# A change to a kernel

A Trainium2 kernel in raw Bass. Each change is traced through the code before it is run; then its result is given, and at the end why.

## The inputs

From the reference program:

~~~python
kernel_name = 'mk_xattn_ffn_d1_seqx_r4_ad5c67'
~~~

The reference program's inputs, by name, type and shape:

~~~text
x: float32 [16, 256, 256]
ctx_1024: float32 [16, 256, 256]
L0_xattn_Wq: float32 [256, 256]
L0_xattn_bq: float32 [256]
L0_xattn_Wk: float32 [256, 256]
L0_xattn_bk: float32 [256]
L0_xattn_Wv: float32 [256, 256]
L0_xattn_bv: float32 [256]
L0_xattn_Wo: float32 [256, 256]
L0_xattn_bo: float32 [256]
L0_ffn_clip_x: float32 [1]
L0_ffn_clip_down: float32 [1]
L0_ffn_w_gate: float32 [704, 256]
L0_ffn_w_up: float32 [704, 256]
L0_ffn_w_down: float32 [256, 704]
~~~

## The kernel

This version passes the check below. Parts that the changes do not touch are left out, as marked.

~~~python
from contextlib import ExitStack
import concourse.bass as bass
from concourse import mybir
FP32, BF16 = mybir.dt.float32, mybir.dt.bfloat16
ACT, ALU, AX = mybir.ActivationFunctionType, mybir.AluOpType, mybir.AxisListType
RMAX = bass.bass_isa.ReduceOp.max
P = 128
NB, N, C = 16, 256, 256
H, D = 16, 16
I = 704
IB = (I + P - 1) // P
IP = IB * P
I_LAST = I - (IB - 1) * P
KC = C // P
NT = N // P
W = NT * C
TOK = NB * N
CH = 512
NCH = TOK // CH
HALF = H // 2
SPLIT_ROWS = 6 * D
SCORE_ROWS = SPLIT_ROWS + 2
PT_RING = 8
PV_SLOTS = (5, 10, 14)
MT0_SLOT = 10
EPS = 1e-5
QMAX = 127.0
MAGIC = 12582912.0
STEPS = NB + 5
LOOP_FROM, LOOP_TO = 5, NB - 1
class Batch:
    def __init__(self, i, off):
        self.i, self.off = i, off
        self.parity = off % 2
        self.active = i is not None or 0 <= off < NB
    def num(self, per, k=0):
        return per * self.off + k if self.i is None else self.i * (2 * per) + (per * self.off + k)
    def turn(self, per, k=0):
        return per * (self.off // 2) + k if self.i is None else self.i * per + (per * (self.off // 2) + k)
def wait(eng, sem, value):
    if isinstance(value, int) and value <= 0:
        return
    eng.wait_ge(sem, value)
def run_steps(eng, step):
    for s in range(-1, LOOP_FROM):
        step(None, s)
    with eng.Fori(LOOP_FROM // 2, LOOP_TO // 2) as i:
        step(i, 1)
        step(i, 2)
    for s in range(LOOP_TO, STEPS):
        step(None, s)
def stages(i, s):
    return [Batch(i, s - lag) for lag in range(-1, 6)]
def build(nc, x, ctxt, wq, bq, wk, bk, wv, bv, wo, bo, clip_x, clip_down, w_gate, w_up, w_down, out):
    es = ExitStack()
    with es:
        def sb(name, shape, dt):
            return es.enter_context(nc.sbuf_tensor(name, shape, dt))
        def sem(name):
            return es.enter_context(nc.semaphore(name))
        arena = sb("arena", [P, IB * TOK], FP32)
        h_all = arena[:, :].rearrange("p (b t) -> p b t", b=IB)
        cursor = [0]
        def carve(words):
            a = arena[:, cursor[0]:cursor[0] + words]
            cursor[0] += words
            assert cursor[0] <= IB * TOK
            return a
        def heads(a):
            return a.bitcast(BF16).rearrange("p (h t) -> p h t", h=H)
        def tiles(a, n=NT):
            return a.rearrange("p (t c) -> p t c", t=n)
        QS = [heads(carve(H * N // 2)) for _ in range(2)]
        KS = [heads(carve(H * N // 2)) for _ in range(2)]
        PT = [carve(NT * N) for _ in range(PT_RING)]
        VP = [carve(NT * H * 32).rearrange("p (t h e) -> p t h e", t=NT, h=H) for _ in range(2)]
# ... lines 77 to 90 left out
        x2 = sb("x2", [P, NB * W], FP32)
        yT = sb("yT", [P, KC * TOK], FP32)
        yT_v = yT[:, :].rearrange("p (k t) -> p k t", k=KC)
        at = [0]
        def stage(words):
            a = yT[:, at[0]:at[0] + words]
            at[0] += words
            assert at[0] <= KC * TOK
            return a
# ... lines 100 to 106 left out
        WT = sb("WT", [P, 4, KC, C], FP32)
        gu_int = [sb(f"gu_int{n}", [P, KC, IP], BF16) for n in range(2)]
        d_int = sb("d_int", [P, IB, C], BF16)
# ... lines 110 to 129 left out
        out_row = sb("out_row", [P, NT * C], FP32)
        gu_scale = sb("gu_scale", [P, 2 * IB], FP32)
# ... lines 132 to 144 left out
        h_max = sb("h_max", [P, NCH * IB], FP32)
        g_col = [sb(f"g_col{n}", [P, 1], FP32) for n in range(2)]
        g_max = [sb(f"g_max{n}", [P, 1], FP32) for n in range(2)]
        a_scale = [sb(f"a_scale{n}", [P, 1], FP32) for n in range(2)]
        a_inv = [sb(f"a_inv{n}", [P, 1], FP32) for n in range(2)]
        y_t = sb("y_t", [P, KC * CH], FP32)
        y_u = sb("y_u", [P, KC * CH], BF16)
        y_q = [sb(f"y_q{n}", [P, KC, CH], BF16) for n in range(2)]
        silu_sb = sb("silu_sb", [P, 2 * CH], FP32)
        silu = [silu_sb[:, n * CH:n * CH + CH] for n in range(2)]
        at[0] = 0
        h_t = stage(IB * CH)
        h_u = stage(IB * CH // 2).bitcast(BF16)
        h_q = [stage(IB * CH // 2).bitcast(BF16).rearrange("p (b t) -> p b t", b=IB) for _ in range(2)]
        o_sb = [y_t[:, :], silu_sb[:, :]]
        bank = [es.enter_context(nc.psum_tensor(f"bank{n}", [P, 512], FP32)) for n in range(8)]
        S, ST, PV, M = bank[0:2], bank[2:4], bank[4:6], bank[6:8]
        q_dram = nc.dram_tensor("q_parts", [P, NB, 3, KC, N], BF16, kind="Internal").ap()
        k_dram = nc.dram_tensor("k_parts", [P, NB, 3, KC, N], BF16, kind="Internal").ap()
        x_v = x.rearrange("b (t p) c -> p b t c", p=P)
        c_v = ctxt.rearrange("b (t p) c -> p b t c", p=P)
        out_v = out.rearrange("b (t p) c -> p (b t) c", p=P)
        attn_w_loaded, ffn_w_loaded, consts_loaded = sem("attn_w_loaded"), sem("ffn_w_loaded"), sem("consts_loaded")
        zeroed, idents_ready, clip_exp = sem("zeroed"), sem("idents_ready"), sem("clip_exp")
# ... lines 169 to 187 left out
        oTt_done, rec_done, on_done = sem("oTt_done"), sem("rec_done"), sem("on_done")
        att_done, att_evac, wo_done, x2_done = sem("att_done"), sem("att_evac"), sem("wo_done"), sem("x2_done")
        ln2_raw, ln2_mv, ln2_var, ln2_rstd = sem("ln2_raw"), sem("ln2_mv"), sem("ln2_var"), sem("ln2_rstd")
        y_done, y_maxed, yT_done, yT_evac = sem("y_done"), sem("y_maxed"), sem("yT_done"), sem("yT_evac")
        col_ready, all_reduced, scale_ready = sem("col_ready"), sem("all_reduced"), sem("scale_ready")
        yt_ready, yu_ready, yq_ready = sem("yt_ready"), sem("yu_ready"), sem("yq_ready")
        gu_done, silu_done, h_done, h_maxed = sem("gu_done"), sem("silu_done"), sem("h_done"), sem("h_maxed")
        ht_ready, hu_ready, hq_ready = sem("ht_ready"), sem("hu_ready"), sem("hq_ready")
        down_done, scaled_done, added_done = sem("down_done"), sem("scaled_done"), sem("added_done")
        out_written = [sem(f"out_written{n}") for n in range(2)]
        W_NAMES = [wq, wk, wv, wo]
        block = es.enter_context(nc.Block())
        @block.sync
        def _(sp):
            for w, dst in zip(W_NAMES, nat):
                sp.dma_start(dst, w.rearrange("(m p) c -> p m c", p=P)).then_inc(attn_w_loaded, 16)
            def load_x(b):
                wait(sp, xhat_done, b.num(1, -1))
                wait(sp, xb_done, b.num(1, -1))
                sp.dma_start(x_sb[b.parity], x_v[:, bass.ds(b.num(1), 1), :, :].rearrange("p o t c -> p (o t) c"))\
                    .then_inc(x_loaded[b.parity], 16)
            def load_c(b):
                wait(sp, cT_done, b.num(1, -1))
                sp.dma_start(c_sb[b.parity], c_v[:, bass.ds(b.num(1), 1), :, :].rearrange("p o t c -> p (o t) c"))\
                    .then_inc(c_loaded[b.parity], 16)
            sp.dma_start(bq_c[:, :], bq.rearrange("(m p) -> p m", p=P), allow_slow_non_contiguous=True).then_inc(consts_loaded, 16)
            sp.dma_start(bk_c[:, :], bk.rearrange("(m p) -> p m", p=P), allow_slow_non_contiguous=True).then_inc(consts_loaded, 16)
            sp.dma_start(bv_r[:, :], bv.partition_broadcast(P)).then_inc(consts_loaded, 16)
            sp.dma_start(bo_r[:, :], bo.partition_broadcast(P)).then_inc(consts_loaded, 16)
# ... lines 217 to 223 left out
            def load_stack(b, half):
                placed = stack_loaded[b.parity][half]
                hs = slice(HALF * half, HALF * half + HALF)
                for dst, src, rows in ((QS, q_dram, ((0, 0), (1, 0), (2, 0), (3, 1), (4, 1), (5, 2))),
                                       (KS, k_dram, ((0, 0), (1, 1), (2, 2), (3, 0), (4, 1), (5, 0)))):
                    for r, part in rows:
                        sp.dma_start(dst[b.parity][D * r:D * r + D, hs, :],
                                     src[:, bass.ds(b.num(1), 1), part, half, :]
                                     .rearrange("(h d) o t -> d (h o) t", d=D)).then_inc(placed, 16)
            def parts_written(b):
                wait(sp, qk_written, b.num(32, 32))
            def place_max(b, half, loads_next=None):
                wait(sp, m_evac, b.num(2, half + 1))
                hs = slice(HALF * half, HALF * half + HALF)
                for part in range(2):
                    r = SPLIT_ROWS + part
                    if part and loads_next:
                        parts_written(loads_next)
                    sp.dma_start(QS[b.parity][r:r + 1, hs, :],
                                 m_row[b.parity][half][HALF * part:HALF * part + HALF, :])\
                        .then_inc(m_placed[b.parity][half], 16)
            def step(i, s):
                N_, A, L, B, C_, _, _ = stages(i, s)
# ... lines 247 to 262 left out
                if A.active:
                    wait(sp, k_split, A.num(1, 1))
                    sp.dma_start(k_dram[:, bass.ds(A.num(1), 1), :, :, :].rearrange("p o r m t -> p (o r) (m t)"), k_p)\
                        .then_inc(qk_written, 16)
                if L.active:
                    wait(sp, st_done, L.num(H, -H))
                    load_stack(L, 1)
            run_steps(sp, step)
            def write_out(i, u):
                c = Batch(i, u)
                wait(sp, added_done, c.num(1, 1))
                sp.dma_start(out_v[:, bass.ds(c.num(4), 4), :], o_sb[u % 2].rearrange("p (t c) -> p t c", t=4))\
                    .then_inc(out_written[u % 2], 16)
            with sp.Fori(0, NCH // 2) as i:
                write_out(i, 0)
                write_out(i, 1)
            for n in range(2):
                sp.wait_ge(out_written[n], 16 * NCH // 2)
        @block.gpsimd
        def _(pool):
            pool.memset(magic[:, :], MAGIC)
            pool.memset(minus_half[:, :], -0.5)
            pool.memset(eps[:, :], EPS)
            pool.memset(zeros[:, :, :], 0.0)
# ... lines 287 to 295 left out
            def split_max(b, half):
                pool.wait_ge(max_done, b.num(H, HALF * half + HALF))
                wait(pool, mT_done, b.num(2, half - 1))
                m = m_neg[b.parity][:, :, HALF * half:HALF * half + HALF]
                pool.tensor_tensor(m_hl[half][:, :, 0:HALF], m, zeros[:, :, :], ALU.add).then_inc(m_hi, 1)
                pool.wait_ge(m_hi, b.num(2, half + 1))
                pool.tensor_tensor(m_hl[half][:, :, HALF:H], m, m_hl[half][:, :, 0:HALF], ALU.subtract)\
                    .then_inc(m_split, 1)
            def rstd(b, mv_done, mv, ve, var_done, out_, last_use, done):
                wait(pool, mv_done, b.num(1, 1))
                pool.tensor_tensor(ve[:, :], mv[:, :, 1], eps[:, :], ALU.add).then_inc(var_done, 1)
                pool.wait_ge(var_done, b.num(1, 1))
                wait(pool, last_use, b.num(1))
                pool.tensor_tensor(out_[:, :], ve[:, :], minus_half[:, :], ALU.pow).then_inc(done, 1)
            def split3(b, evac, f, parts, part_done, split_done):
                pool.wait_ge(evac, b.num(1, 1))
                pool.tensor_tensor(rest, f, parts[:, 0, :], ALU.subtract)
                pool.tensor_tensor(parts[:, 1, :], f, parts[:, 0, :], ALU.subtract).then_inc(part_done, 1)
                pool.wait_ge(part_done, b.num(1, 1))
                pool.tensor_tensor(parts[:, 2, :], rest, parts[:, 1, :], ALU.subtract).then_inc(split_done, 1)
                pool.wait_ge(split_done, b.num(1, 1))
            def step(i, s):
                N_, A, L, B, C_, D_, E = stages(i, s)
# ... lines 319 to 332 left out
                if N_.active:
                    if i is None and s == -1:
                        pool.wait_ge(consts_loaded, 96)
                    pool.wait_ge(x_loaded[N_.parity], N_.turn(16, 16))
                    pool.tensor_tensor(x2[:, bass.ds(N_.num(W), W)].rearrange("p (t c) -> p t c", t=NT), x_sb[N_.parity],
                                       bo_r[:, :].unsqueeze(1).broadcast_to([P, NT, C]), ALU.add).then_inc(xb_done, 1)
                    rstd(N_, ln1_mv, mv1, ve1, ln1_var, rstd1, xhat_done, ln1_rstd)
                if A.active:
                    split3(A, k_evac, k_f, k_p, k_part, k_split)
                if D_.active:
                    rstd(D_, ln2_mv, mv2, ve2, ln2_var, rstd2, y_done, ln2_rstd)
            run_steps(pool, step)
            for n in range(2):
                pool.wait_ge(col_ready, n + 1)
                pool.partition_all_reduce(g_max[n][:, :], g_col[n][:, :], P, RMAX).then_inc(all_reduced, 1)
            def add_residual(i, u):
                c = Batch(i, u)
                pool.wait_ge(scaled_done, c.num(2, 2))
                pool.tensor_tensor(o_sb[u % 2], o_sb[u % 2], x2[:, bass.ds(c.num(2 * W), 2 * W)], ALU.add)\
                    .then_inc(added_done, 1)
            with pool.Fori(0, NCH // 2) as i:
                add_residual(i, 0)
                add_residual(i, 1)
        @block.scalar
        def _(act):
            def evac_weights(w):
                act.wait_ge(wt_transposed, w + 1)
                nc.scalar.activation(WT[:, w, :, :].rearrange("p k c -> p (k c)"), bank[w][:, :], ACT.Copy)\
                    .then_inc(wt_copied, 1)
            for w in range(4):
                evac_weights(w)
            act.wait_ge(consts_loaded, 96)
            nc.scalar.activation(clip_e[:, :], clips[:, :], ACT.Exp, scale=-1.0).then_inc(clip_exp, 1)
            nc.scalar.activation(bq4[:, :], bq_c[:, :], ACT.Copy, scale=0.25).then_inc(bq_ready, 1)
            act.wait_ge(bq_ready, 1)
            def round_weights(n):
                blocks = IB if n < 2 else KC
                src = gu_nat[n] if n < 2 else d_nat
                dst = quant[n].rearrange("p (m c) -> p m c", m=blocks)
                act.wait_ge(w_inv_ready, n + 1)
                for b in range(blocks):
                    k = n * IB + b
                    last = nc.scalar.activation(dst[:, b, :], src[:, b, :], ACT.Identity, scale=w_inv[:, k:k + 1],
                                                bias=magic[:, :])
                last.then_inc(w_rounded, 1)
            def evac_ints():
                act.wait_ge(int_transposed, 1)
                for n in range(2):
                    for k in range(KC):
                        nc.scalar.activation(gu_int[n][:, k, :], bank[2 * n + k][:, :].bitcast(BF16)[:, 0:IP], ACT.Copy)
                for k in range(2):
                    nc.scalar.activation(d_int[:, 3 * k:3 * k + 3, :].rearrange("p b c -> p (b c)"),
                                         bank[4 + k][:, :].bitcast(BF16)[:, 0:3 * C], ACT.Copy)
                act.wait_ge(d_row_done, 1)
                nc.scalar.activation(d_row[:, :], M[0][:, 0:C], ACT.Copy).then_inc(int_copied, 1)
            def evac_max(b, half, at_):
                act.wait_ge(mT_done, b.num(2, half + 1))
                wait(act, m_placed[b.parity][half], b.turn(32))
                src = at_[:, :].bitcast(BF16)
                nc.scalar.activation(m_row[b.parity][half][:, :], src[0:H, 0:N], ACT.Copy).then_inc(m_evac, 1)
            def evac_o(b, half):
                act.wait_ge(pv_done, b.num(4, 2 * half + 2))
                wait(act, oTt_done, b.num(2))
                nc.scalar.activation(oT[:, 2 * half:2 * half + 2, :].rearrange("p g t -> p (g t)"), PV[half][:, :], ACT.Copy)\
                    .then_inc(oT_evac, 1)
            def evac_qk(b, done, src, dst, parts, last_use, scale, bias, evac):
                act.wait_ge(done, b.num(1, 1))
                wait(act, last_use, b.num(1))
                wait(act, qk_written, b.num(32))
                for to in (dst, parts[:, 0, :]):
                    for m in range(KC):
                        last = nc.scalar.activation(to[:, m * N:m * N + N], src[:, m * N:m * N + N], ACT.Identity,
                                                    scale=scale, bias=bias[:, m:m + 1])
                last.then_inc(evac, 1)
            def step(i, s):
                N_, A, L, B, C_, D_, E = stages(i, s)
                for h in range(H):
# ... lines 410 to 413 left out
                    if h == 0 and A.active:
                        act.wait_ge(cT_done, A.num(1, 1))
                        wait(act, v_done, A.num(1))
                        nc.scalar.activation(cT.rearrange("p k t -> p (k t)"), M[1][:, :], ACT.Copy).then_inc(cT_evac, 1)
                    if h == 2 and D_.active:
                        evac_o(D_, 1)
# ... lines 420 to 425 left out
                    if h == 7 and D_.active:
                        act.wait_ge(att_done, D_.num(1, 1))
                        wait(act, wo_done, D_.num(1))
                        nc.scalar.activation(attT.rearrange("p k t -> p (k t)"), M[1][:, :], ACT.Copy).then_inc(att_evac, 1)
                    if h == 11 and C_.active:
                        evac_o(C_, 0)
                    if h == MT0_SLOT and B.active:
                        evac_max(B, 0, M[0])
                    if h == 14 and A.active:
                        act.wait_ge(v_done, A.num(1, 1))
                        wait(act, vp_done, A.num(1, -1))
                        nc.scalar.activation(v_sb[A.parity], M[0][:, :], ACT.Copy).then_inc(v_evac, 1)
                    if h == 12 and E.active:
                        act.wait_ge(yT_done, E.num(1, 1))
                        nc.scalar.activation(yT_v[:, :, bass.ds(E.num(N), N)],
                                             M[1][:, :].rearrange("p (k t) -> p k t", k=KC), ACT.Copy).then_inc(yT_evac, 1)
                if i is None and s == 0:
                    for n in range(3):
# ... lines 444 to 447 left out
            act.wait_ge(scale_ready, 1)
            act.wait_ge(yT_evac, NB)
            def quant_y(c):
                wait(act, yu_ready, c.num(1))
                nc.scalar.activation(y_t[:, :].rearrange("p (k t) -> p k t", k=KC), yT_v[:, :, bass.ds(c.num(CH), CH)],
                                     ACT.Identity, scale=a_inv[0][:, :], bias=magic[:, :]).then_inc(yt_ready, 1)
            def gate_chunk(i, u, more):
                c = Batch(i, u)
                if more:
                    quant_y(Batch(i, u + 1))
                for b in range(IB):
                    n = IB * (u % 2) + b
                    act.wait_ge(gu_done, c.num(IB, b + 1))
                    wait(act, h_done, c.num(IB, b - 1))
                    nc.scalar.activation(silu[n % 2], bank[2 * (n % 4)][:, :], ACT.Silu,
                                         scale=gu_scale[:, b:b + 1]).then_inc(silu_done, 1)
            quant_y(Batch(None, 0))
            gate_chunk(None, 0, True)
            gate_chunk(None, 1, True)
            with act.Fori(1, NCH // 2 - 1) as i:
                gate_chunk(i, 0, True)
                gate_chunk(i, 1, True)
            gate_chunk(None, NCH - 2, True)
            gate_chunk(None, NCH - 1, False)
            act.wait_ge(scale_ready, 2)
            act.wait_ge(h_done, NCH * IB)
            act.wait_ge(gu_done, NCH * IB)
            def quant_h(i, u):
                c = Batch(i, u)
                wait(act, hu_ready, c.num(1))
                nc.scalar.activation(h_t.rearrange("p (b t) -> p b t", b=IB), h_all[:, :, bass.ds(c.num(CH), CH)],
                                     ACT.Identity, scale=a_inv[1][:, :], bias=magic[:, :]).then_inc(ht_ready, 1)
            quant_h(None, 0)
            quant_h(None, 1)
            with act.Fori(1, NCH // 2) as i:
                quant_h(i, 0)
                quant_h(i, 1)
        @block.vector
        def _(dve):
            own = [0]
            def own_step(ins):
                own[0] += 1
                ins.then_inc(vec_step, 1)
                dve.wait_ge(vec_step, own[0])
# ... lines 492 to 516 left out
            def weight_ints():
                for n in range(3):
                    dve.wait_ge(w_rounded, n + 1)
                    nc.vector.tensor_scalar(n_int[n], quant[n], MAGIC, QMAX, ALU.subtract, ALU.min).then_inc(int_ready, 1)
            def stats(src, raw, raw_done):
                for t in range(NT):
                    last = nc.vector.bn_stats(raw[:, t, :], src[:, t, :])
                last.then_inc(raw_done, 1)
            def aggregate(raw, mv, mv_done):
                for t in range(NT):
                    last = nc.vector.bn_aggr(mv[:, t, :], raw[:, t, :])
                last.then_inc(mv_done, 1)
            def normalise(dst, src, mv, rs):
                for t in range(NT):
                    last = nc.vector.tensor_scalar(dst[:, t, :], src[:, t, :], mv[:, t, 0:1], rs[:, t:t + 1],
                                                   ALU.subtract, ALU.mult)
                return last
            def step(i, s):
                N_, A, L, B, C_, D_, E = stages(i, s)
# ... lines 536 to 538 left out
                for h in range(H):
                    if h == 7 and N_.active:
                        dve.wait_ge(x_loaded[N_.parity], N_.turn(16, 16))
                    if h == 8 and N_.active:
                        dve.wait_ge(ln1_raw, N_.num(1, 1))
# ... lines 544 to 547 left out
                    if B.active:
# ... lines 549 to 551 left out
                        nc.vector.tensor_reduce(m_neg[B.parity][:, :, h], S[h % 2][:, :].rearrange("p (t k) -> p t k", t=NT),
                                                AX.X, ALU.max, negate=True).then_inc(max_done, 1)
                    if h == 0 and A.active:
                        dve.wait_ge(xT_done, A.num(1, 1))
# ... lines 556 to 571 left out
                    if h == 10 and D_.active:
                        dve.wait_ge(wo_done, D_.num(1, 1))
                        dve.wait_ge(xb_done, D_.num(1, 1))
                        nc.vector.tensor_tensor(x2_b, M[1][:, :], x2_b, ALU.add).then_inc(x2_done, 1)
                    if h == 11 and D_.active:
                        stats(x2_t, raw2, ln2_raw)
                    if h == 12 and D_.active:
                        aggregate(raw2, mv2, ln2_mv)
                    if h == 13 and N_.active:
                        dve.wait_ge(ln1_rstd, N_.num(1, 1))
                        wait(dve, xT_done, N_.num(1))
                        normalise(xhat, x_sb[N_.parity], mv1, rstd1).then_inc(xhat_done, 1)
                    if h == 2 and E.active:
                        dve.wait_ge(ln2_rstd, E.num(1, 1))
# ... lines 586 to 589 left out
                    if h == 4 and E.active:
                        dve.wait_ge(y_done, E.num(1, 1))
                        nc.vector.tensor_reduce(y_max[:, bass.ds(E.num(1), 1)], y_sb.rearrange("p t c -> p (t c)"), AX.X,
                                                ALU.max, apply_absolute_value=True).then_inc(y_maxed, 1)
                if i is None and s == -1:
                    weight_scales()
# ... lines 596 to 598 left out
            def activation_scale(n, col_src):
                nc.vector.tensor_reduce(g_col[n][:, :], col_src, AX.X, ALU.max).then_inc(col_ready, 1)
                dve.wait_ge(all_reduced, n + 1)
                own_step(nc.vector.tensor_scalar(a_scale[n][:, :], g_max[n][:, :], clip_s[:, n:n + 1], 1.0 / QMAX,
                                                 ALU.mult, ALU.mult))
            dve.wait_ge(y_maxed, NB)
            activation_scale(0, y_max[:, :])
            nc.vector.tensor_scalar(gu_scale[:, :], w_scale[:, 0:2 * IB], a_scale[0][:, :], None, ALU.mult)
            nc.vector.reciprocal(a_inv[0][:, :], a_scale[0][:, :]).then_inc(scale_ready, 1)
            def quant_y(c):
                wait(dve, yq_ready, c.num(1))
                dve.wait_ge(yt_ready, c.num(1, 1))
                nc.vector.tensor_scalar(y_u[:, :], y_t[:, :], MAGIC, QMAX, ALU.subtract, ALU.min).then_inc(yu_ready, 1)
                dve.wait_ge(yu_ready, c.num(1, 1))
                wait(dve, gu_done, c.num(IB, -IB))
                nc.vector.tensor_scalar(y_q[c.parity][:, :, :].rearrange("p k t -> p (k t)"), y_u[:, :], -QMAX - 1.0, None,
                                        ALU.max).then_inc(yq_ready, 1)
            def gate_chunk(i, u, more):
                c = Batch(i, u)
                if more:
                    quant_y(Batch(i, u + 1))
                for b in range(IB):
                    n = IB * (u % 2) + b
                    h = h_all[:, b, bass.ds(c.num(CH), CH)]
                    dve.wait_ge(silu_done, c.num(IB, b + 1))
                    nc.vector.scalar_tensor_tensor(h, bank[2 * (n % 4) + 1][:, :], gu_scale[:, IB + b:IB + b + 1],
                                                   silu[n % 2], ALU.mult, ALU.mult).then_inc(h_done, 1)
                    dve.wait_ge(h_done, c.num(IB, b + 1))
                    nc.vector.tensor_reduce(h_max[:, bass.ds(c.num(IB, b), 1)], h, AX.X, ALU.max,
                                            apply_absolute_value=True).then_inc(h_maxed, 1)
            quant_y(Batch(None, 0))
            gate_chunk(None, 0, True)
            gate_chunk(None, 1, True)
            with dve.Fori(1, NCH // 2 - 1) as i:
                gate_chunk(i, 0, True)
                gate_chunk(i, 1, True)
            gate_chunk(None, NCH - 2, True)
            gate_chunk(None, NCH - 1, False)
            dve.wait_ge(h_maxed, NCH * IB)
            activation_scale(1, h_max[:, :])
            for t in range(NT):
                nc.vector.tensor_scalar(out_row[:, t * C:t * C + C], d_row[:, :], a_scale[1][:, :], None, ALU.mult)
            own_step(nc.vector.reciprocal(a_inv[1][:, :], a_scale[1][:, :]))
            nc.vector.tensor_copy(clip_e[:, 0:1], a_inv[1][:, :]).then_inc(scale_ready, 1)
            def quant_h(i, u):
                c = Batch(i, u)
                wait(dve, hq_ready, c.num(1))
                dve.wait_ge(ht_ready, c.num(1, 1))
                nc.vector.tensor_scalar(h_u, h_t, MAGIC, QMAX, ALU.subtract, ALU.min).then_inc(hu_ready, 1)
                dve.wait_ge(hu_ready, c.num(1, 1))
                wait(dve, down_done, c.num(2, -2))
                nc.vector.tensor_scalar(h_q[u % 2].rearrange("p b t -> p (b t)"), h_u, -QMAX - 1.0, None, ALU.max)\
                    .then_inc(hq_ready, 1)
            def scale_out(i, u):
                c = Batch(i, u)
                for j in range(2):
                    dve.wait_ge(down_done, c.num(2, j + 1))
                    if j == 0:
                        wait(dve, out_written[u % 2], c.turn(16))
                    nc.vector.tensor_tensor(o_sb[u % 2][:, j * W:j * W + W], bank[2 * (u % 2) + j][:, :], out_row[:, :],
                                            ALU.mult).then_inc(scaled_done, 1)
            quant_h(None, 0)
            quant_h(None, 1)
            scale_out(None, 0)
            quant_h(None, 2)
            scale_out(None, 1)
            quant_h(None, 3)
            with dve.Fori(2, NCH // 2) as i:
                scale_out(i, -2)
                quant_h(i, 0)
                scale_out(i, -1)
                quant_h(i, 1)
            scale_out(None, NCH - 2)
            scale_out(None, NCH - 1)
        @block.tensor
        def _(pe):
            pe.wait_ge(idents_ready, 2)
            pe.wait_ge(attn_w_loaded, 64)
            for w in range(4):
                for m in range(KC):
# ... lines 679 to 704 left out
            def transposes(dst, src):
                for t in range(NT):
                    for k in range(KC):
                        last = nc.tensor.transpose(dst[:, k * N + t * P:k * N + t * P + P], src[:, t, k * P:k * P + P],
                                                   ident[:, :])
                return last
            def project(dst, w, src, m):
                for k in range(KC):
                    last = nc.tensor.matmul(dst[:, m * N:m * N + N], WT[:, w, k, m * P:m * P + P], src[:, k, :],
                                            start=(k == 0), stop=(k == KC - 1))
                return last
            def project_tokens(dst, w, src, t):
                for k in range(KC):
                    last = nc.tensor.matmul(dst[:, t * C:t * C + C], src[:, k, t * P:t * P + P], WT[:, w, k, :],
                                            start=(k == 0), stop=(k == KC - 1))
                return last
# ... lines 721 to 734 left out
            def transpose_max(b, half, to):
                pe.wait_ge(m_split, b.num(2, half + 1))
                dst = to[:, :].bitcast(BF16)
                for t in range(NT):
                    last = nc.tensor.transpose(dst[0:H, t * P:t * P + P], m_hl[half][:, t, :], ident16[:, :])
                last.then_inc(mT_done, 1)
            def step(i, s):
                N_, A, L, B, C_, D_, E = stages(i, s)
                for h in range(H):
                    if B.active:
                        if h % HALF == 0:
                            pe.wait_ge(stack_loaded[B.parity][h // HALF], B.turn(192, 192))
                        wait(pe, max_done, B.num(H, h - 1))
                        q, k = QS[B.parity], KS[B.parity]
# ... lines 749 to 752 left out
                    if C_.active:
                        if h % HALF == 0:
                            pe.wait_ge(m_placed[C_.parity][h // HALF], C_.turn(32, 32))
                        wait(pe, exp_done, C_.num(H, h - 1))
                        q, k = QS[C_.parity], KS[C_.parity]
# ... lines 758 to 761 left out
                    if h == 0 and A.active:
                        pe.wait_ge(xhat_done, A.num(1, 1))
                        wait(pe, v_evac, A.num(1))
                        transposes(M[0], xhat).then_inc(xT_done, 1)
                        pe.wait_ge(c_loaded[A.parity], A.turn(16, 16))
                        wait(pe, cT_evac, A.num(1))
                        wait(pe, yT_evac, A.num(1, -5))
                        wait(pe, x2_done, A.num(1, -4))
                        if C_.active:
                            wait(pe, m_evac, C_.num(2))
                        transposes(M[1], c_sb[A.parity]).then_inc(cT_done, 1)
                    if h == 1 and D_.active:
                        pv_group(D_, 3)
# ... lines 775 to 835 left out
            run_steps(pe, step)
            pe.wait_ge(yT_evac, NB)
            def gate_chunk(i, u):
                c = Batch(i, u)
                pe.wait_ge(yq_ready, c.num(1, 1))
                for b in range(IB):
                    n = IB * (u % 2) + b
                    wait(pe, h_done, c.num(IB, b - 3))
                    for g in range(2):
                        for k in range(KC):
                            last = nc.tensor.matmul(bank[2 * (n % 4) + g][:, :], gu_int[g][:, k, b * P:b * P + P],
                                                    y_q[u % 2][:, k, :], start=(k == 0), stop=(k == KC - 1))
                    last.then_inc(gu_done, 1)
            gate_chunk(None, 0)
            gate_chunk(None, 1)
            with pe.Fori(1, NCH // 2) as i:
                gate_chunk(i, 0)
                gate_chunk(i, 1)
            pe.wait_ge(h_done, NCH * IB)
            def down_chunk(i, u):
                c = Batch(i, u)
                pe.wait_ge(hq_ready, c.num(1, 1))
                for j in range(2):
                    wait(pe, scaled_done, c.num(2, j - 3))
                    for t in range(2):
                        for b in range(IB):
                            o = (2 * j + t) * P
                            last = nc.tensor.matmul(bank[2 * (u % 2) + j][:, t * C:t * C + C], h_q[u % 2][:, b, o:o + P],
                                                    d_int[:, b, :], start=(b == 0), stop=(b == IB - 1))
                    last.then_inc(down_done, 1)
            down_chunk(None, 0)
            down_chunk(None, 1)
            with pe.Fori(1, NCH // 2) as i:
                down_chunk(i, 0)
                down_chunk(i, 1)
_INS = ["x", "ctx_1024", "L0_xattn_Wq", "L0_xattn_bq", "L0_xattn_Wk", "L0_xattn_bk", "L0_xattn_Wv", "L0_xattn_bv",
        "L0_xattn_Wo", "L0_xattn_bo", "L0_ffn_clip_x", "L0_ffn_clip_down", "L0_ffn_w_gate", "L0_ffn_w_up",
        "L0_ffn_w_down"]
def kernel(**inputs):
    import numpy as _np
    import concourse.bacc as _bacc
    from concourse import mybir as _mybir
    from concourse.bass_utils import run_bass_kernel_spmd as _run
    nc = _bacc.Bacc("TRN2", target_bir_lowering=False, num_devices=1)
    arrays, args = {}, []
    for name in _INS:
        a = _np.ascontiguousarray(inputs[name])
        arrays[f"in_{name}"] = a
        args.append(nc.dram_tensor(f"in_{name}", a.shape, _mybir.dt.from_np(a.dtype), kind="ExternalInput").ap())
    args.append(nc.dram_tensor("out_0", (NB, N, C), _mybir.dt.float32, kind="ExternalOutput").ap())
# ... lines 886 to 889 left out
~~~

## The check

Each version is built for the chip and then run in the instruction-level simulator with its race detector on. The run must end, and the outputs must be finite and agree with the reference within bounds. A version can fail by a data race, a semaphore race, a deadlock, NaN or inf, wrong values, a read of memory that it has not written, or a refusal by the build. The simulator fills memory that was never written with NaN and refuses most reads of bytes that still belong to an earlier tile.

## Change 1, to the kernel above

~~~diff
--- before.py
+++ after.py
@@ -17,6 +17,7 @@
 TOK = NB * N
 CH = 512
 NCH = TOK // CH
+UNROLL = 4
 HALF = H // 2
 SPLIT_ROWS = 6 * D
 SCORE_ROWS = SPLIT_ROWS + 2
@@ -29,14 +30,15 @@
 STEPS = NB + 5
 LOOP_FROM, LOOP_TO = 5, NB - 1
 class Batch:
-    def __init__(self, i, off):
-        self.i, self.off = i, off
-        self.parity = off % 2
+    def __init__(self, i, off, steps=2):
+        self.i, self.off, self.steps = i, off, steps
+        self.parity = off % steps
         self.active = i is not None or 0 <= off < NB
     def num(self, per, k=0):
-        return per * self.off + k if self.i is None else self.i * (2 * per) + (per * self.off + k)
+        return per * self.off + k if self.i is None else self.i * (self.steps * per) + (per * self.off + k)
     def turn(self, per, k=0):
-        return per * (self.off // 2) + k if self.i is None else self.i * per + (per * (self.off // 2) + k)
+        before = per * (self.off // self.steps) + k
+        return before if self.i is None else self.i * per + before
 def wait(eng, sem, value):
     if isinstance(value, int) and value <= 0:
         return
@@ -153,10 +155,10 @@
         silu_sb = sb("silu_sb", [P, 2 * CH], FP32)
         silu = [silu_sb[:, n * CH:n * CH + CH] for n in range(2)]
         at[0] = 0
-        h_t = stage(IB * CH)
-        h_u = stage(IB * CH // 2).bitcast(BF16)
-        h_q = [stage(IB * CH // 2).bitcast(BF16).rearrange("p (b t) -> p b t", b=IB) for _ in range(2)]
-        o_sb = [y_t[:, :], silu_sb[:, :]]
+        h_t = [stage(IB * N) for _ in range(2)]
+        h_u = [stage(IB * N // 2).bitcast(BF16) for _ in range(2)]
+        h_q = [stage(IB * N // 2).bitcast(BF16).rearrange("p (b t) -> p b t", b=IB) for _ in range(2)]
+        o_sb = [y_t[:, 0:W], y_t[:, W:2 * W], silu_sb[:, 0:W], silu_sb[:, W:2 * W]]
         bank = [es.enter_context(nc.psum_tensor(f"bank{n}", [P, 512], FP32)) for n in range(8)]
         S, ST, PV, M = bank[0:2], bank[2:4], bank[4:6], bank[6:8]
         q_dram = nc.dram_tensor("q_parts", [P, NB, 3, KC, N], BF16, kind="Internal").ap()
@@ -191,10 +193,10 @@
         y_done, y_maxed, yT_done, yT_evac = sem("y_done"), sem("y_maxed"), sem("yT_done"), sem("yT_evac")
         col_ready, all_reduced, scale_ready = sem("col_ready"), sem("all_reduced"), sem("scale_ready")
         yt_ready, yu_ready, yq_ready = sem("yt_ready"), sem("yu_ready"), sem("yq_ready")
-        gu_done, silu_done, h_done, h_maxed = sem("gu_done"), sem("silu_done"), sem("h_done"), sem("h_maxed")
+        gu_done, silu_done, h_done = sem("gu_done"), sem("silu_done"), sem("h_done")
         ht_ready, hu_ready, hq_ready = sem("ht_ready"), sem("hu_ready"), sem("hq_ready")
         down_done, scaled_done, added_done = sem("down_done"), sem("scaled_done"), sem("added_done")
-        out_written = [sem(f"out_written{n}") for n in range(2)]
+        out_written = [sem(f"out_written{n}") for n in range(UNROLL)]
         W_NAMES = [wq, wk, wv, wo]
         block = es.enter_context(nc.Block())
         @block.sync
@@ -268,16 +270,13 @@
                     wait(sp, st_done, L.num(H, -H))
                     load_stack(L, 1)
             run_steps(sp, step)
-            def write_out(i, u):
-                c = Batch(i, u)
-                wait(sp, added_done, c.num(1, 1))
-                sp.dma_start(out_v[:, bass.ds(c.num(4), 4), :], o_sb[u % 2].rearrange("p (t c) -> p t c", t=4))\
-                    .then_inc(out_written[u % 2], 16)
-            with sp.Fori(0, NCH // 2) as i:
-                write_out(i, 0)
-                write_out(i, 1)
-            for n in range(2):
-                sp.wait_ge(out_written[n], 16 * NCH // 2)
+            with sp.Fori(0, NB // UNROLL) as i:
+                for u in range(UNROLL):
+                    b = Batch(i, u, UNROLL)
+                    wait(sp, added_done, b.num(1, 1))
+                    sp.dma_start(out_v[:, bass.ds(b.num(NT), NT), :], tiles(o_sb[u])).then_inc(out_written[u], 16)
+            for n in range(UNROLL):
+                sp.wait_ge(out_written[n], 16 * NB // UNROLL)
         @block.gpsimd
         def _(pool):
             pool.memset(magic[:, :], MAGIC)
@@ -342,17 +341,16 @@
                 if D_.active:
                     rstd(D_, ln2_mv, mv2, ve2, ln2_var, rstd2, y_done, ln2_rstd)
             run_steps(pool, step)
-            for n in range(2):
+            def reduce_partitions(n):
                 pool.wait_ge(col_ready, n + 1)
                 pool.partition_all_reduce(g_max[n][:, :], g_col[n][:, :], P, RMAX).then_inc(all_reduced, 1)
-            def add_residual(i, u):
-                c = Batch(i, u)
-                pool.wait_ge(scaled_done, c.num(2, 2))
-                pool.tensor_tensor(o_sb[u % 2], o_sb[u % 2], x2[:, bass.ds(c.num(2 * W), 2 * W)], ALU.add)\
-                    .then_inc(added_done, 1)
-            with pool.Fori(0, NCH // 2) as i:
-                add_residual(i, 0)
-                add_residual(i, 1)
+            reduce_partitions(0)
+            reduce_partitions(1)
+            with pool.Fori(0, NB // UNROLL) as i:
+                for u in range(UNROLL):
+                    b = Batch(i, u, UNROLL)
+                    pool.wait_ge(scaled_done, b.num(1, 1))
+                    pool.tensor_tensor(o_sb[u], o_sb[u], x2[:, bass.ds(b.num(W), W)], ALU.add).then_inc(added_done, 1)
         @block.scalar
         def _(act):
             def evac_weights(w):
@@ -473,15 +471,15 @@
             act.wait_ge(h_done, NCH * IB)
             act.wait_ge(gu_done, NCH * IB)
             def quant_h(i, u):
-                c = Batch(i, u)
-                wait(act, hu_ready, c.num(1))
-                nc.scalar.activation(h_t.rearrange("p (b t) -> p b t", b=IB), h_all[:, :, bass.ds(c.num(CH), CH)],
+                b = Batch(i, u, UNROLL)
+                wait(act, hu_ready, b.num(1, -1))
+                nc.scalar.activation(h_t[u % 2].rearrange("p (b t) -> p b t", b=IB), h_all[:, :, bass.ds(b.num(N), N)],
                                      ACT.Identity, scale=a_inv[1][:, :], bias=magic[:, :]).then_inc(ht_ready, 1)
-            quant_h(None, 0)
-            quant_h(None, 1)
-            with act.Fori(1, NCH // 2) as i:
-                quant_h(i, 0)
-                quant_h(i, 1)
+            for u in range(UNROLL):
+                quant_h(None, u)
+            with act.Fori(1, NB // UNROLL) as i:
+                for u in range(UNROLL):
+                    quant_h(i, u)
         @block.vector
         def _(dve):
             own = [0]
@@ -621,11 +619,9 @@
                     n = IB * (u % 2) + b
                     h = h_all[:, b, bass.ds(c.num(CH), CH)]
                     dve.wait_ge(silu_done, c.num(IB, b + 1))
-                    nc.vector.scalar_tensor_tensor(h, bank[2 * (n % 4) + 1][:, :], gu_scale[:, IB + b:IB + b + 1],
-                                                   silu[n % 2], ALU.mult, ALU.mult).then_inc(h_done, 1)
-                    dve.wait_ge(h_done, c.num(IB, b + 1))
-                    nc.vector.tensor_reduce(h_max[:, bass.ds(c.num(IB, b), 1)], h, AX.X, ALU.max,
-                                            apply_absolute_value=True).then_inc(h_maxed, 1)
+                    nc.vector.tensor_tensor_reduce(h, bank[2 * (n % 4) + 1][:, :], silu[n % 2],
+                                                   gu_scale[:, IB + b:IB + b + 1], 0.0, ALU.mult, ALU.abs_max,
+                                                   h_max[:, bass.ds(c.num(IB, b), 1)]).then_inc(h_done, 1)
             quant_y(Batch(None, 0))
             gate_chunk(None, 0, True)
             gate_chunk(None, 1, True)
@@ -634,42 +630,36 @@
                 gate_chunk(i, 1, True)
             gate_chunk(None, NCH - 2, True)
             gate_chunk(None, NCH - 1, False)
-            dve.wait_ge(h_maxed, NCH * IB)
+            dve.wait_ge(h_done, NCH * IB)
             activation_scale(1, h_max[:, :])
             for t in range(NT):
                 nc.vector.tensor_scalar(out_row[:, t * C:t * C + C], d_row[:, :], a_scale[1][:, :], None, ALU.mult)
             own_step(nc.vector.reciprocal(a_inv[1][:, :], a_scale[1][:, :]))
             nc.vector.tensor_copy(clip_e[:, 0:1], a_inv[1][:, :]).then_inc(scale_ready, 1)
-            def quant_h(i, u):
-                c = Batch(i, u)
-                wait(dve, hq_ready, c.num(1))
-                dve.wait_ge(ht_ready, c.num(1, 1))
-                nc.vector.tensor_scalar(h_u, h_t, MAGIC, QMAX, ALU.subtract, ALU.min).then_inc(hu_ready, 1)
-                dve.wait_ge(hu_ready, c.num(1, 1))
-                wait(dve, down_done, c.num(2, -2))
-                nc.vector.tensor_scalar(h_q[u % 2].rearrange("p b t -> p (b t)"), h_u, -QMAX - 1.0, None, ALU.max)\
-                    .then_inc(hq_ready, 1)
-            def scale_out(i, u):
-                c = Batch(i, u)
-                for j in range(2):
-                    dve.wait_ge(down_done, c.num(2, j + 1))
-                    if j == 0:
-                        wait(dve, out_written[u % 2], c.turn(16))
-                    nc.vector.tensor_tensor(o_sb[u % 2][:, j * W:j * W + W], bank[2 * (u % 2) + j][:, :], out_row[:, :],
-                                            ALU.mult).then_inc(scaled_done, 1)
-            quant_h(None, 0)
-            quant_h(None, 1)
-            scale_out(None, 0)
-            quant_h(None, 2)
-            scale_out(None, 1)
-            quant_h(None, 3)
-            with dve.Fori(2, NCH // 2) as i:
-                scale_out(i, -2)
-                quant_h(i, 0)
-                scale_out(i, -1)
-                quant_h(i, 1)
-            scale_out(None, NCH - 2)
-            scale_out(None, NCH - 1)
+            def down_step(i, u):
+                first, second, scaled = [Batch(i, u + lead, UNROLL) for lead in (1, 0, -2)]
+                if first.active:
+                    wait(dve, hq_ready, first.num(1, -1))
+                    dve.wait_ge(ht_ready, first.num(1, 1))
+                    nc.vector.tensor_scalar(h_u[first.off % 2], h_t[first.off % 2], MAGIC, QMAX, ALU.subtract, ALU.min)\
+                        .then_inc(hu_ready, 1)
+                if second.active:
+                    dve.wait_ge(hu_ready, second.num(1, 1))
+                    wait(dve, down_done, second.num(1, -1))
+                    nc.vector.tensor_scalar(h_q[second.off % 2].rearrange("p b t -> p (b t)"), h_u[second.off % 2],
+                                            -QMAX - 1.0, None, ALU.max).then_inc(hq_ready, 1)
+                if scaled.active:
+                    n = scaled.parity
+                    dve.wait_ge(down_done, scaled.num(1, 1))
+                    wait(dve, out_written[n], scaled.turn(16))
+                    nc.vector.tensor_tensor(o_sb[n], bank[n][:, :], out_row[:, :], ALU.mult).then_inc(scaled_done, 1)
+            for u in range(-1, UNROLL):
+                down_step(None, u)
+            with dve.Fori(1, NB // UNROLL - 1) as i:
+                for u in range(UNROLL):
+                    down_step(i, u)
+            for u in range(NB - UNROLL, NB + 2):
+                down_step(None, u)
         @block.tensor
         def _(pe):
             pe.wait_ge(idents_ready, 2)
@@ -852,22 +842,20 @@
                 gate_chunk(i, 0)
                 gate_chunk(i, 1)
             pe.wait_ge(h_done, NCH * IB)
-            def down_chunk(i, u):
-                c = Batch(i, u)
-                pe.wait_ge(hq_ready, c.num(1, 1))
-                for j in range(2):
-                    wait(pe, scaled_done, c.num(2, j - 3))
-                    for t in range(2):
-                        for b in range(IB):
-                            o = (2 * j + t) * P
-                            last = nc.tensor.matmul(bank[2 * (u % 2) + j][:, t * C:t * C + C], h_q[u % 2][:, b, o:o + P],
-                                                    d_int[:, b, :], start=(b == 0), stop=(b == IB - 1))
-                    last.then_inc(down_done, 1)
-            down_chunk(None, 0)
-            down_chunk(None, 1)
-            with pe.Fori(1, NCH // 2) as i:
-                down_chunk(i, 0)
-                down_chunk(i, 1)
+            def down_batch(i, u):
+                b = Batch(i, u, UNROLL)
+                pe.wait_ge(hq_ready, b.num(1, 1))
+                wait(pe, scaled_done, b.num(1, -3))
+                for t in range(NT):
+                    for k in range(IB):
+                        last = nc.tensor.matmul(bank[u % UNROLL][:, t * C:t * C + C], h_q[u % 2][:, k, t * P:t * P + P],
+                                                d_int[:, k, :], start=(k == 0), stop=(k == IB - 1))
+                last.then_inc(down_done, 1)
+            for u in range(UNROLL):
+                down_batch(None, u)
+            with pe.Fori(1, NB // UNROLL) as i:
+                for u in range(UNROLL):
+                    down_batch(i, u)
 _INS = ["x", "ctx_1024", "L0_xattn_Wq", "L0_xattn_bq", "L0_xattn_Wk", "L0_xattn_bk", "L0_xattn_Wv", "L0_xattn_bv",
         "L0_xattn_Wo", "L0_xattn_bo", "L0_ffn_clip_x", "L0_ffn_clip_down", "L0_ffn_w_gate", "L0_ffn_w_up",
         "L0_ffn_w_down"]
~~~

### Trace

1. The diff, hunk by hunk.
- `UNROLL = 4` is new; `Batch` gains `steps=2`, used by `parity`, `num` and `turn`.
- `h_t`, `h_u` and `h_q` become pairs of 256-token slots in yT; `o_sb` becomes four W-wide slots in `y_t` and `silu_sb`.
- `h_maxed` goes; `out_written` grows to four semaphores.
- SP output loop: one batch per trip step, four slots.
- Pool: `reduce_partitions` and a residual loop per batch.
- ACT `quant_h`: per batch, two `h_t` slots.
- DVE gate: `tensor_tensor_reduce` replaces two instructions, and `h_done` replaces `h_maxed`.
- DVE tail: `down_step` with three leads, over banks 0 to 3.
- PE: `down_batch`, one bank per batch.

2. `Batch`. With the default `steps=2`, `num` gives `i*(2*per)+...` and `turn` divides by 2, as before, so attention and gate callers keep their values. With 4 steps, batch b=4i+u has `num(1,1)`=4i+u+1, `num(N)`=1024i+256u, and `turn(16)`=16i+16*(off//4). For off=-2, -2//4=-1 and -2%4=2: at i=1 the batch is 2, slot 2, turn 0, which is floor(2/4)=0. The arithmetic is right for negative leads.

3. Buffers. `h_t` takes 2*6*256=3072 words, as before. `h_u` takes 2*768=1536, as before. `h_q` takes 2*768=1536 against 3072. The cursor ends at 6144 of KC*TOK=8192. Each `h_q` slot is 768 words, 1536 bf16, which rearranges to 6 by 256. `y_t` and `silu_sb` are each 1024 wide, and W=2*256=512, so the four `o_sb` slots are disjoint and inside.

4. Can the new slots overwrite gate data in use? ACT reads yT in `quant_y`; it then waits `h_done` and `gu_done` for all NCH*IB=48, and gu_done for the last chunk depends on yq_ready, hence on DVE having consumed `y_t`. Only after that does ACT write `h_t`. DVE writes `h_u` after `ht_ready`, so after the same point. `y_t` was last read by DVE with `yu_ready` waited, and `silu_sb` by the gate instruction whose `h_done` reaches 48, waited by `dve.wait_ge(h_done, NCH * IB)`.

5. Gate instruction. `tensor_tensor_reduce(h, bank[...], silu[n % 2], gu_scale[...], 0.0, ALU.mult, ALU.abs_max, h_max[...])`. One tensor is PSUM and one SBUF, within the one-PSUM-input limit that the Trainium skill states for VectorE; the output and accumulator column are fp32 in SBUF. Is a [P, 1] scale legal there? The Trainium skill says that a scalar operand is an fp32 immediate or a [P, 1] per-partition operand; it does not list this builder's arguments. Read in order they are product, scale, initial value, two operators, accumulator. That gives h=(up*silu)*scale and max(|0|, |h|...). Multiplication order differs from (up*scale)*silu only in rounding. The reading of the argument order remains the residual risk.

6. Who relied on the removed waits? The old `dve.wait_ge(h_done, c.num(IB, b + 1))` guarded the separate reduce's read of h. That read is gone. `h_max` is read only in `activation_scale(1, ...)`, behind `h_done` >= 48; the increment is on the instruction that writes it. The Trainium skill treats an accumulator write as a second part of the op, and the increment is placed on the whole op. ACT reads h_all after its own `h_done` >= 48. PE's `h_done` >= b-3 and ACT's b-1 keep their counts: one increment per block. Within the gate, `y_u` and `y_q` have their own waits `yq_ready` and `gu_done`. No waiter on `h_maxed` remains in the printed lines; the left-out lines of the engine blocks precede the FFN or sit in attention, and are not judged.

7. ACT `quant_h`. Batch b writes `h_t[b%2]` last read for batch b-2. The wait `hu_ready` >= b-1 means batches 0..b-2 consumed. b=0 and 1 skip; b=2 waits 1; i=1,u=0 (b=4) waits 3; b=15 waits 14. The slice ends at 3840+256=4096=TOK. Python loop 0..3 plus `Fori(1, 4)` makes 16.

8. DVE `down_step(u)`, with first=u+1, second=u, scaled=u-2. Prologue u=-1..3; the loop i=1,2 covers u=4..11; the tail range(12, 18) covers u=12..17. First runs 0..15 (u=15 gives 16, inactive), second 0..15, scaled 0..15. Each batch occurs once.
- First writes `h_u[(u+1)%2]`, last read by batch u-1's clamp: `hq_ready` >= u, met by the previous step.
- It needs `ht_ready` >= u+2.
- Second waits `hu_ready` >= u+1, so h_u has landed, and `down_done` >= u-1, so PE has finished batch u-2 on the same `h_q` slot.
- Scaled waits `down_done` >= u-1 and the slot's output DMA.

9. Does the ring deadlock? At u=4, ACT's batch 5 needs hu_ready >= 4, already met at step u=2. Second needs down_done >= 3, PE batch 2, which needs hq_ready 3 (done at u=2) and scaled_done >= -1. At u=8, PE batch 6 needs scaled_done >= 4, batch 3, done at u=5. At u=17, scaled=15 needs down_done 16; PE 15 needs scaled_done >= 13, batch 12, done at u=14. Every wait points to an earlier step, so the circle stays open.

10. PSUM. PE batch b writes `bank[u % UNROLL]`, b%4. The prior reader is DVE's batch b-4; `scaled_done` >= b-3 covers it. While PE writes bank b%4, DVE reads only a bank whose `down_done` has arrived: at u=5 it reads bank 3, and PE cannot reach batch 7 before scaled_done is 4. Before batch 0, PE waits `h_done` >= 48, which clears the gate's readers, silu included. Two `start` groups share a bank, t=0 then t=1. The Trainium skill says that a first matmul clears bits, not data, over the bank; the t=0 group is complete by then, since matmuls complete in order, and t=1 uses columns 256..511.

11. Matmul operands: `h_q[u % 2][:, k, t*P:...]` is 128 by 128, `d_int[:, k, :]` is 128 by 256, and the output columns are 256 wide. Six blocks accumulate. `out_row` is NT*C=512, matching the bank. It was written before the `own_step` reciprocal that DVE waits for.

12. Output. Pool b waits `scaled_done` >= b+1 and adds x2[512b:512b+512]. SP waits `added_done` >= b+1 and writes two tiles at 2b, `tiles(o_sb[u])` being (2, 256). DVE re-uses slot n for batch 4+n after `out_written[n]` >= 16, for 8+n after 32, for 12+n after 48. Each slot has one DMA in flight per semaphore, which satisfies the skill's warning about shared DMA semaphores. The final wait is 16*16//4=64, four writes of 16. Pool's in-place add follows DVE's write by semaphore.

13. Weighing. Counts, slots and banks close at first, middle and last trips. The riskiest new access is the accumulator column `h_max` from the fused instruction, closed by `dve.wait_ge(h_done, NCH * IB)`. What remains is a refusal or different arithmetic in `tensor_tensor_reduce` with a per-partition scale; nothing printed shows one. A pass is forecast.

Verdict before the run: it passes the check (chance of passing: 79 in 100).

### Result

The version was refused by the build.

~~~text
AssertionError: tensor_tensor_reduce: (op0=mult, op1=abs_max) has no custom-DVE op; supported combos are [('add', 'add'), ('add', 'max'), ('add', 'min'), ('mult', 'add'), ('mult', 'max'), ('subtract', 'max')]
  line 874, in kernel: build(nc, *args)
  line 483, in build: @block.vector
  line 626, in _: gate_chunk(None, 0, True)
  line 622, in gate_chunk: nc.vector.tensor_tensor_reduce(h, bank[2 * (n % 4) + 1][:, :], silu[n % 2],
~~~

## Trying a fix

The build refuses `tensor_tensor_reduce` with op0=mult and op1=abs_max; the message lists six supported pairs. The trace is line 626, `gate_chunk(None, 0, True)`, to the call at line 622, so the first gate block stops the build. The change's fused call set it off. The listed ("mult", "max") would miss a negative `h` of larger magnitude, shrinking the quantisation scale. A repair must supply the magnitude maximum: the earlier `scalar_tensor_tensor` and `tensor_reduce` with `apply_absolute_value=True`. The reduce needs its own `h_done` wait, and since `h_done` then precedes it, `activation_scale(1, ...)` needs `h_maxed` again. No other printed line calls the refused form. The 256-token tail stays.

~~~diff
--- before.py
+++ after.py
@@ -194,5 +194,5 @@
         col_ready, all_reduced, scale_ready = sem("col_ready"), sem("all_reduced"), sem("scale_ready")
         yt_ready, yu_ready, yq_ready = sem("yt_ready"), sem("yu_ready"), sem("yq_ready")
-        gu_done, silu_done, h_done = sem("gu_done"), sem("silu_done"), sem("h_done")
+        gu_done, silu_done, h_done, h_maxed = sem("gu_done"), sem("silu_done"), sem("h_done"), sem("h_maxed")
         ht_ready, hu_ready, hq_ready = sem("ht_ready"), sem("hu_ready"), sem("hq_ready")
         down_done, scaled_done, added_done = sem("down_done"), sem("scaled_done"), sem("added_done")
@@ -620,7 +620,9 @@
                     h = h_all[:, b, bass.ds(c.num(CH), CH)]
                     dve.wait_ge(silu_done, c.num(IB, b + 1))
-                    nc.vector.tensor_tensor_reduce(h, bank[2 * (n % 4) + 1][:, :], silu[n % 2],
-                                                   gu_scale[:, IB + b:IB + b + 1], 0.0, ALU.mult, ALU.abs_max,
-                                                   h_max[:, bass.ds(c.num(IB, b), 1)]).then_inc(h_done, 1)
+                    nc.vector.scalar_tensor_tensor(h, bank[2 * (n % 4) + 1][:, :], gu_scale[:, IB + b:IB + b + 1],
+                                                   silu[n % 2], ALU.mult, ALU.mult).then_inc(h_done, 1)
+                    dve.wait_ge(h_done, c.num(IB, b + 1))
+                    nc.vector.tensor_reduce(h_max[:, bass.ds(c.num(IB, b), 1)], h, AX.X, ALU.max,
+                                            apply_absolute_value=True).then_inc(h_maxed, 1)
             quant_y(Batch(None, 0))
             gate_chunk(None, 0, True)
@@ -631,5 +633,5 @@
             gate_chunk(None, NCH - 2, True)
             gate_chunk(None, NCH - 1, False)
-            dve.wait_ge(h_done, NCH * IB)
+            dve.wait_ge(h_maxed, NCH * IB)
             activation_scale(1, h_max[:, :])
             for t in range(NT):
~~~

Both gate instructions ran in the passing kernel, so the refusal should go. Each block adds one to `h_done` and one to `h_maxed`; 8 chunks of 6 blocks make 48, the count awaited. DVE's own `h_done` wait also covers the last reads of `silu_sb`. The remaining risk is the tail that the refusal hid: `down_step`'s counts, the shared slots, and a wait of zero on `out_written` in the loop's first trip. These counts close on paper, so a pass is likelier. Chance of passing: 87 in 100.

The patched version passed the check.

The pass confirms that the refusal is gone and that the 256-token tail, which the refusal had kept from being run, agrees with the reference within the bounds; the patched version was not run on a chip. The patch cures the fault for the check. It gives up the gate part of the change: the fused call and the removal of `h_maxed`. The three hunks were run only together, so none is proven alone.

## Why change 1 failed

The build's list of operator pairs decides the case: `tensor_tensor_reduce` rests on a custom-DVE op, and a pair off that list has none. The assertion comes while the vector block is traced, before any semaphore or buffer matters. The kernel before the change was safe because its absolute value was the flag `apply_absolute_value=True` on `tensor_reduce`, so it never asked for a fused pair.

On a chip. The build refuses this version, so no program exists and nothing reaches a chip.

The trace in hindsight. Step 5 went wrong. It asked whether a [P, 1] scale was legal and what the argument order was, and read `ALU.mult, ALU.abs_max` as arithmetic without asking whether that pair exists for this instruction. The printed hint was the old line, which took its absolute value from a flag beside a plain `ALU.max`, not from an operator. Step 13 named a refusal of this very instruction, but tied it to the scale and dismissed it because "nothing printed shows one".

Step 9 also miscounts. `scaled_done` is awaited with `b.num(1, -3)`, so batch 6 needs 3 (batch 2, scaled at u=4) and batch 15 needs 12 (batch 11, scaled at u=13). The trace wrote 4 and 13. No cycle appears with the right numbers, and the patched version ran to its end.

To carry over. When a change fuses an elementwise op and a reduction into one `tensor_tensor_reduce`, check the exact (op0, op1) pair against the builder's supported combinations, as well as operands and argument order. An absolute value that was a flag on the old reduction may have no counterpart in the fused op.
